# Re-pacing of input loads and Pool gathers, merged scatter matmuls, and a transposed operand order in the edge-splitting step

A Trainium2 kernel in raw Bass, reviewed for correctness before it was run.

## The reference

~~~python
import numpy as np
import jax
import jax.numpy as jnp
def _softmax(x, axis=-1):
    return jax.nn.softmax(x, axis=axis)
def _gelu(x):
    return jax.nn.gelu(x, approximate=True)
def _silu(x):
    return jax.nn.silu(x)
def _sigmoid(x):
    return jax.nn.sigmoid(x)
def _layernorm(x, axis=-1, eps=1e-05):
    m = jnp.mean(x, axis=axis, keepdims=True)
    v = jnp.var(x, axis=axis, keepdims=True)
    return (x - m) / jnp.sqrt(v + eps)
def _scatter_add(tgt, idx, src, axis=0):
    return tgt.at[idx].add(src)
def _segment_sum(src, seg, n):
    return jax.ops.segment_sum(src, seg, n)
kernel_name = 'mk_gnn_preln_d1_gnn_r8_fca230'
def setup_inputs(seed: int=0):
    np.random.seed(seed)
    _w = jnp.asarray
    def _rec_inputs():
        import jax
        import jax.numpy as jnp
        _gk = jax.random.key(seed)
        x = -0.000202 + 1 * jax.random.normal(jax.random.fold_in(_gk, 1), (6250, 64), jnp.float32)
        _s = jax.random.randint(jax.random.fold_in(_gk, 2), (100000,), 0, 6250, jnp.int32)
        _d = jax.random.randint(jax.random.fold_in(_gk, 3), (100000,), 0, 6250, jnp.int32)
        _loop = jnp.arange(6250, dtype=jnp.int32)
        src = jnp.concatenate([_s, _d, _loop])
        dst = jnp.concatenate([_d, _s, _loop])
        _o = jnp.argsort(dst, stable=True)
        src = src[_o]
        dst = dst[_o]
        edge_attr_64 = -5.16925e-05 + 1.00005 * jax.random.normal(jax.random.fold_in(_gk, 11), (206250, 64), jnp.float32)
        return (x, src, dst, edge_attr_64)
    x, src, dst, edge_attr_64 = _rec_inputs()
    def _L0_gnn_setup():
        import jax, jax.numpy as jnp
        import numpy as np
        N_NODES = 12500
        N_EDGES = 200000
        D = 64
        key = jax.random.key(seed)
        ks = jax.random.split(key, 7)
        x = jax.random.normal(ks[0], (N_NODES, D), dtype=jnp.float32)
        edge_index = jax.random.randint(ks[1], (2, N_EDGES), 0, N_NODES, dtype=jnp.int64)
        edge_attr = jax.random.normal(ks[2], (N_EDGES, D), dtype=jnp.float32)
        s = 1.0 / np.sqrt(D)
        W1 = jax.random.normal(ks[3], (D, D), dtype=jnp.float32) * s
        b1 = jnp.zeros((D,), dtype=jnp.float32)
        W2 = jax.random.normal(ks[4], (D, D), dtype=jnp.float32) * s
        b2 = jnp.zeros((D,), dtype=jnp.float32)
        return {'x': x, 'edge_index': edge_index, 'edge_attr': edge_attr, 'W1': W1, 'b1': b1, 'W2': W2, 'b2': b2}
    _L0_gnn_all = _L0_gnn_setup()
    _L0_gnn_in = {k: v for k, v in _L0_gnn_all.items() if k in ('W1', 'b1', 'W2', 'b2')}
    del _L0_gnn_all
    return {'x': x, 'src': src, 'dst': dst, 'edge_attr_64': edge_attr_64, 'L0_gnn_W1': _L0_gnn_in['W1'], 'L0_gnn_b1': _L0_gnn_in['b1'], 'L0_gnn_W2': _L0_gnn_in['W2'], 'L0_gnn_b2': _L0_gnn_in['b2']}
def reference(x, src, dst, edge_attr_64, L0_gnn_W1, L0_gnn_b1, L0_gnn_W2, L0_gnn_b2):
    import jax
    import jax.numpy as jnp
    def _L0_gnn_ref(x, edge_index, edge_attr, W1, b1, W2, b2):
        import jax, jax.numpy as jnp
        import numpy as np
        N_NODES = 12500
        N_EDGES = 200000
        D = 64
        src = edge_index[0]
        dst = edge_index[1]
        msg = jax.nn.relu(x[src] + edge_attr)
        agg = jax.ops.segment_sum(msg, dst, num_segments=x.shape[0])
        h = x + agg
        h = jax.nn.relu(h @ W1 + b1)
        return h @ W2 + b2
    edge_index = jnp.stack([src, dst])
    h = jnp.maximum(_layernorm(x, axis=-1), 0.0)
    x = x + _L0_gnn_ref(h, edge_index, edge_attr_64, L0_gnn_W1, L0_gnn_b1, L0_gnn_W2, L0_gnn_b2)
    return x
_drawn_inputs = setup_inputs
def setup_inputs(seed=0):
    import zlib
    import numpy as np
    out = dict(_drawn_inputs(seed))
    spreads = {'L0_gnn_b1': (0.0, 0.8), 'L0_gnn_b2': (0.0, 0.8)}
    factors = {}
    for name, (base, spread) in spreads.items():
        noise = np.random.default_rng([zlib.crc32(name.encode()), seed]).standard_normal(out[name].shape)
        drawn = base * np.exp(spread * noise) if base else spread * noise
        out[name] = jnp.asarray(drawn.astype(out[name].dtype))
    for name, factor in factors.items():
        out[name] = (out[name] * factor).astype(out[name].dtype)
    return out
~~~

## The kernel before

This version passed the check below.

Parts that the change does not touch are left out, as marked.

~~~python
from contextlib import ExitStack
import numpy as np
import concourse.bass as bass
from concourse import mybir
from concourse.alu_op_type import AluOpType as ALU
ACT = mybir.ActivationFunctionType
F32 = mybir.dt.float32
I32 = mybir.dt.int32
AX_X = mybir.AxisListType.X
P = 128
D = 64
EPS = 1e-5
N_NODES = 6250
N_EDGES = 206250
NODES_PER_PART = -(-N_NODES // P)
NODES_PAD = NODES_PER_PART * P
GROUP = 7
N_GROUPS = NODES_PER_PART // GROUP
assert N_GROUPS * GROUP == NODES_PER_PART
TILES_PER_CHUNK = 13
CHUNK = TILES_PER_CHUNK * P
N_CHUNKS = -(-N_EDGES // CHUNK)
EDGES_PAD = N_CHUNKS * CHUNK
SLOTS = 4
PAIR = 2
PAIRS = SLOTS // PAIR
TURNS = N_CHUNKS // SLOTS
assert TURNS * SLOTS == N_CHUNKS
MARGIN = 8
WIN = 64
AGG_COLS = MARGIN + NODES_PAD + WIN
BLOCK = 64
QUARTER = 32
ENDS = 2
SEGMENT_STEPS = 3
N_BLOCKS = NODES_PAD // BLOCK
BANK = 512
TURN_ROWS = (4, GROUP - 4)
TURNS_BESIDE = ((0, 1, 2, 3), (4, 5), (6,), ())
FIRST_HALF = 4
NEAR_CHUNKS, FAR_CHUNKS = slice(0, 3 * SLOTS), slice(3 * SLOTS, N_CHUNKS)
STEP_COLS = GROUP * P // 2
EARLY_GROUPS = N_GROUPS - 1
EARLY_NODES = EARLY_GROUPS * GROUP * P
LAST_ROWS = 3
PARTS = [range(g * GROUP, (g + 1) * GROUP) for g in range(EARLY_GROUPS)] + \
    [range(EARLY_GROUPS * GROUP, NODES_PER_PART - LAST_ROWS), range(NODES_PER_PART - LAST_ROWS, NODES_PER_PART)]
PENULT = EARLY_GROUPS
LAST = PENULT + 1
LAST_NODES = PARTS[LAST][0] * P
LAST_CHUNK = -(-LAST_NODES * N_EDGES // (N_NODES * CHUNK)) + 4
STEPS = [(part, start, start + STEP_COLS) for part in range(EARLY_GROUPS) for start in (0, STEP_COLS)] + \
    [(part, 0, len(PARTS[part]) * P) for part in (PENULT, LAST)]
EARLY_CHUNK = -(-EARLY_NODES * N_EDGES // (N_NODES * CHUNK)) + 4
EARLY_TURNS = range(28, TURNS)
assert SLOTS * EARLY_TURNS[0] <= EARLY_CHUNK + 2
PE_TILES = (4, 4, 4, 4)
PE_FIRST = (3, 4, 4, 4)
PE_LAST = ((4, 4, 4, 4), (3, 4, 3, 4), (3, 3, 2, 2))
PE_MAX = max(PE_TILES)
PE_TURN = sum(PE_TILES)
assert PE_FIRST[-1] == PE_TILES[-1] and PE_MAX == max(*PE_FIRST, *PE_LAST[0], *PE_LAST[1], *PE_LAST[2])
CAND = GROUP
KEY_BLOCKS = N_GROUPS
DVE_BLOCKS = 2
CAND_BANKS = 4
F16 = mybir.dt.float16
BF16 = mybir.dt.bfloat16
SCALE = 2048.0
assert D ** 0.5 * SCALE < 65504
ROUND = 1.5 * 2.0 ** 23
def pe_tiles(t, u):
    if isinstance(t, int):
        return PE_FIRST[u] if t == 0 else PE_LAST[t - EARLY_TURNS[0]][u] if t in EARLY_TURNS else PE_TILES[u]
    return PE_TILES[u]
def pool_tiles(t, u):
    return TILES_PER_CHUNK - pe_tiles(t, u)
def pe_before(t, u, i=0):
    if isinstance(t, int):
        return sum(pe_tiles(c // SLOTS, c % SLOTS) for c in range(t * SLOTS + u)) + i
# ... lines 81 to 102 left out
EARLY_AT = EARLY_CHUNK + 5
# ... lines 104 to 106 left out
PENULT_STEP, LAST_STEP = len(STEPS) - 2, len(STEPS) - 1
# ... lines 108 to 111 left out
def build(nc, x_rows, x_cols, src_t, src_keys, src_cands, dst_t, base_t, edges_t, w1, b1, w2, b2, out):
    h_table = nc.dram_tensor("h_table", [NODES_PAD, D], F32, kind="Internal").ap()
    h_store = h_table.rearrange("(a p b) d -> p a (b d)", a=N_GROUPS, p=P)
    key_table = nc.dram_tensor("key_table", [P, P * PE_MAX], F16, kind="Internal").ap()
    with ExitStack() as ctx:
        def sb(name, shape, dt=F32):
            return ctx.enter_context(nc.sbuf_tensor(name, shape, dt))
        def sem(name):
            return ctx.enter_context(nc.semaphore(name))
# ... lines 121 to 127 left out
        x_b = sb("x_b", [P, NODES_PER_PART, D])
        row_sum = sb("row_sum", [P, NODES_PER_PART])
        row_mean = sb("row_mean", [P, NODES_PER_PART])
        row_ssq = sb("row_ssq", [P, NODES_PER_PART])
        row_std = sb("row_std", [P, NODES_PER_PART])
        row_rstd = sb("row_rstd", [P, NODES_PER_PART])
        root_seen = sb("root_seen", [P, 1])
        early_base = sb("early_base", [P, 1])
        last_base = sb("last_base", [P, 1])
        outside_0 = sb("outside_0", [P, 1])
        outside_1 = sb("outside_1", [P, 1])
        eps_col = sb("eps_col", [P, 1])
        iota_i = sb("iota_i", [P, P], I32)
        iota_p = sb("iota_p", [P, 1], I32)
        iota_f = sb("iota_f", [P, P])
        iota_pf = sb("iota_pf", [P, 1])
        ident = sb("ident", [P, P])
        ones_col = sb("ones_col", [P, 1])
        dst_i = sb("dst_i", [P, N_CHUNKS, TILES_PER_CHUNK], I32)
        base_i = sb("base_i", [P, N_CHUNKS], I32)
        base_f = sb("base_f", [P, N_CHUNKS])
        side = sb("side", [P, N_CHUNKS, ENDS, TILES_PER_CHUNK])
        offset = sb("offset", [P, N_CHUNKS, ENDS])
        place = sb("place", [P, N_CHUNKS, ENDS])
        place_max = sb("place_max", [P, 1])
# ... lines 153 to 196 left out
        ps_edge = ctx.enter_context(nc.psum_tensor("ps_edge", [P, 2 * BANK], F32))
        ps = [ctx.enter_context(nc.psum_tensor(f"ps{i}", [P, BANK], F32)) for i in range(2)] + \
            [ps_edge[:, i * BANK:(i + 1) * BANK] for i in range(2)]
        edge_near = ps_edge[:, 0:TILES_PER_CHUNK * D].rearrange("p (r d) -> p r d", d=D)
        ps_cand = [ctx.enter_context(nc.psum_tensor(f"ps_cand{i}", [P, BANK], F32)) for i in range(CAND_BANKS)]
# ... lines 202 to 257 left out
        g_step = sem("g_step")
        g_accumulated = sem("g_accumulated")
        layer1_done = sem("layer1_done")
        z1_ready = sem("z1_ready")
        layer2_done = sem("layer2_done")
        out_ready = sem("out_ready")
        out_stored = sem("out_stored")
        again_layer1 = sem("again_layer1")
        again_z1 = sem("again_z1")
        again_layer2 = sem("again_layer2")
        again_out = sem("again_out")
        again_stored = sem("again_stored")
        def gather_rows(u, tiles, signal, released=None):
            for r in range(tiles):
                if released is not None and r in released:
                    nc.gpsimd.wait_ge(cands_ready, released[r])
                    nc.gpsimd.sem_inc(slot_taken, 1)
                nc.gpsimd.indirect_dma_start(
                    out=gath[u][:, r, :], out_offset=None, in_=h_table,
                    in_offset=bass.IndirectOffsetOnAxis(ap=idx[u][:, r:r + 1], axis=0),
                ).then_inc(signal, 16)
        def first(t):
            return isinstance(t, int) and t == 0
        def back(t, u, n):
            turns = (n - u + SLOTS - 1) // SLOTS
            return t - turns, u - n + turns * SLOTS
        def near(t):
            return not (isinstance(t, int) and (t == 0 or t in EARLY_TURNS))
        def iota_grid(n):
            return iota_f[:, 0:n].unsqueeze(1).to_broadcast([P, TILES_PER_CHUNK, n])
        def scatter_ends(u, bank, signal):
            for k in range(ENDS):
                for d in range(0, D, QUARTER):
                    last = nc.tensor.matmul(bank[k * D + d:k * D + d + QUARTER, 0:WIN],
                                            ends[u][:, k, d:d + QUARTER], onehot[u][:, k, :], start=True, stop=True)
            last.then_inc(signal, 1)
        def scatter_strays(bank, signal):
            for r in range(TILES_PER_CHUNK):
                half = slice(r % 2 * D, r % 2 * D + D)
                last = nc.tensor.matmul(bank[half, 0:BLOCK], msg[:, r, :], stray_hot[:, r, :], start=(r < 2),
                                        stop=(r >= TILES_PER_CHUNK - 2))
            last.then_inc(signal, 1)
        def turn_bank(g, k):
            return g % 2 * len(TURN_ROWS) + k
        def centre(engine, g):
            return engine.tensor_tensor(x_a[:, group_rows(g), :], x_a[:, group_rows(g), :],
                                        row_mean[:, group_rows(g)].unsqueeze(2).to_broadcast([P, GROUP, D]),
                                        ALU.subtract)
        def group_rows(g):
            return slice(g * GROUP, (g + 1) * GROUP)
        def first_layer(k, bank, done, last_read):
            part, start, stop = STEPS[k]
            node = MARGIN + PARTS[part][0] * P
            if last_read is not None:
                nc.tensor.wait_ge(*last_read)
            nc.tensor.matmul(bank[0:D, 0:stop - start], w1_sb[:, :], agg[:, node + start:node + stop],
                             start=True, stop=True).then_inc(done, 1)
        def first_relu(k, bank, done, ready):
            part, start, stop = STEPS[k]
            nc.scalar.wait_ge(done, k + 1)
            nc.scalar.activation(z1[0:D, part % 2, start:stop], bank[0:D, 0:stop - start], ACT.Relu,
                                 bias=b1_sb[:, 0:1]).then_inc(ready, 1)
        def second_layer(part, bank, ready, done, last_read):
            nc.tensor.wait_ge(ready, steps_through(part))
            if last_read is not None:
                nc.tensor.wait_ge(*last_read)
            for i in range(len(PARTS[part])):
                last = nc.tensor.matmul(bank[:, i * D:(i + 1) * D], z1[:, part % 2, i * P:(i + 1) * P],
                                        w2_sb[:, :], start=True, stop=True)
            last.then_inc(done, 1)
        def part_rows(part):
            return slice(PARTS[part][0], PARTS[part][-1] + 1)
        def add_residual(part, bank, done, ready):
            nc.vector.wait_ge(done, part + 1)
            nc.vector.tensor_tensor(out_sb[:, part_rows(part), :], x_b[:, part_rows(part), :],
                                    bank[:, 0:len(PARTS[part]) * D].rearrange("p (j d) -> p j d", d=D),
                                    ALU.add).then_inc(ready, 1)
        def store_out(part, ready, stored):
            nc.sync.wait_ge(ready, part + 1)
            nc.sync.dma_start(out[:, part_rows(part), :], out_sb[:, part_rows(part), :]).then_inc(stored, 16)
        block = ctx.enter_context(nc.Block())
        @block.sync
        def _(sp):
            for g in range(1, N_GROUPS, 2):
                sp.dma_start(x_a[:, group_rows(g), :], x_rows[:, g, :, :]).then_inc(x_loaded[g], 16)
            sp.dma_start(src_k[:, :], src_keys).then_inc(keys_loaded, 16)
            for h in range(PAIRS):
                sp.dma_start(idx_pair[h][:, :, :], src_t[:, h * PAIR:(h + 1) * PAIR, :]).then_inc(idx_loaded[h], 16)
            sp.wait_ge(keys_made, 1)
            sp.dma_start(key_table, key_h[:, :]).then_inc(keys_stored, 16)
            sp.wait_ge(keys_stored, 16)
            for h in range(PAIRS):
                sp.dma_start(key_pair[h][:, :, :].rearrange("p c e -> p (c e)"),
                             key_table[h * PAIR:(h + 1) * PAIR].rearrange("c e -> (c e)").partition_broadcast(P)
                             ).then_inc(key_loaded[h], 16)
            for g in range(N_GROUPS):
                sp.wait_ge(h_ready, g + 1)
                sp.dma_start(h_store[:, g, :], h_a[:, group_rows(g), :].rearrange("p b d -> p (b d)")
                             ).then_inc(h_stored, 16)
            for h in range(PAIRS):
                sp.dma_start(edge_pair[h][:, :, :, :], edges_t[:, h * PAIR:(h + 1) * PAIR, :, :]
                             ).then_inc(edge_loaded[h], 16)
            def load_pair(t, h):
                rows = bass.ds(t * SLOTS + h * PAIR, PAIR)
                end = (h + 1) * PAIR
                sp.wait_ge(keyhot_ready, t * SLOTS + (end - SLOTS))
                sp.wait_ge(act_hots, t * SLOTS + (end - SLOTS))
                sp.dma_start(key_pair[h][:, :, :].rearrange("p c e -> p (c e)"),
                             key_table[rows].rearrange("c e -> (c e)").partition_broadcast(P)
                             ).then_inc(key_loaded[h], 16)
                for u in range(h * PAIR, end):
                    sp.wait_ge(gathered[u], 16 * pool_through(t - 1, u) if isinstance(t, int) else
                               t * (16 * pool_tiles(1, u)) + 16 * (pool_tiles(0, u) - pool_tiles(1, u)))
                sp.dma_start(idx_pair[h][:, :, :], src_t[:, rows, :]).then_inc(idx_loaded[h], 16)
                sp.wait_ge(summed, t * SLOTS + (end - SLOTS))
                sp.dma_start(edge_pair[h][:, :, :, :], edges_t[:, rows, :, :]).then_inc(edge_loaded[h], 16)
            sp.wait_ge(summed, 1)
            sp.dma_start(b1_sb[:, :], b1).then_inc(weights_loaded, 16)
            for half in range(2):
                sp.dma_start(w1_sb[half * D:(half + 1) * D, :], w1).then_inc(weights_loaded, 16)
            sp.dma_start(w2_sb[0:D, :], w2).then_inc(weights_loaded, 16)
            sp.dma_start(w2_sb[D:D + 1, :], b2).then_inc(weights_loaded, 16)
            sp.dma_start(x_b[:, :, :], x_cols).then_inc(weights_loaded, 16)
            with sp.Fori(1, EARLY_TURNS[0]) as t:
                for h in range(PAIRS):
                    load_pair(t, h)
            for t in EARLY_TURNS:
                for h in range(PAIRS):
                    load_pair(t, h)
            for part in range(LAST):
                store_out(part, out_ready, out_stored)
            sp.wait_ge(flag_ready, 1)
            flag = sp.value_load(outside_i[0:1, 0:1], min_val=0, max_val=P)
            with sp.If(flag > 0):
                with sp.Fori(0, N_CHUNKS) as c:
                    sp.wait_ge(g_free, c + 1)
                    sp.dma_start(idx_pair[0][:, 0:1, :], src_t[:, bass.ds(c, 1), :]).then_inc(g_idx_loaded, 16)
                    sp.dma_start(edge_pair[0][:, 0:1, :, :], edges_t[:, bass.ds(c, 1), :, :]).then_inc(g_edge_loaded, 16)
                for part in range(LAST):
                    store_out(part, again_out, again_stored)
# ... lines 398 to 401 left out
        def _(pool):
            nc.gpsimd.iota(iota_i[:, :], [[1, P]], base=0, channel_multiplier=0).then_inc(iota_made, 1)
            nc.gpsimd.iota(iota_p[:, :], [[0, 1]], base=0, channel_multiplier=1).then_inc(iota_made, 1)
            nc.gpsimd.iota(key_iota_i[:, :], [[P, KEY_BLOCKS]], base=0, channel_multiplier=1).then_inc(iota_made, 1)
            for g in range(N_GROUPS):
                pool.wait_ge(mean_ready, g + 1)
                centre(nc.gpsimd, g).then_inc(centred, 1)
            pool.wait_ge(h_stored, 16 * N_GROUPS)
            for u in range(SLOTS):
                pool.wait_ge(idx_loaded[u // PAIR], 16)
                gather_rows(u, pool_tiles(0, u), gathered[u])
            def gather_chunk(t, u):
                pool.wait_ge(idx_loaded[u // PAIR], t * 16 + 16)
                pool.wait_ge(summed, t * SLOTS + (u + 1 - SLOTS))
                old_t, old_u = back(t, u, 2)
                n, m = pool_tiles(t, u), pe_tiles(old_t, old_u)
                gather_rows(u, n, gathered[u], {i * n // m: pe_before(old_t, old_u, i) + 1 for i in range(m)})
            with pool.Fori(1, EARLY_TURNS[0]) as t:
                for u in range(SLOTS):
                    gather_chunk(t, u)
            for t in EARLY_TURNS:
                for u in range(SLOTS):
                    gather_chunk(t, u)
            pool.wait_ge(flag_ready, 1)
            flag = pool.value_load(outside_i[0:1, 0:1], min_val=0, max_val=P)
            with pool.If(flag > 0):
                with pool.Fori(0, N_CHUNKS) as c:
                    pool.wait_ge(g_free, c + 1)
                    pool.wait_ge(g_idx_loaded, c * 16 + 16)
# ... lines 431 to 433 left out
        def _(act):
            for g in range(0, N_GROUPS, 2):
                act.dma_start(x_a[:, group_rows(g), :], x_rows[:, g, :, :]).then_inc(x_loaded[g], 16)
            act.dma_start(dst_i[:, :, :], dst_t).then_inc(meta_loaded, 16)
            act.dma_start(base_i[:, :], base_t.partition_broadcast(P)).then_inc(meta_loaded, 16)
            act.dma_start(src_c[:, :, :], src_cands).then_inc(meta_loaded, 16)
            act.wait_ge(consts_made, 1)
            nc.scalar.activation(root_seen[:, :], eps_col[:, :], ACT.Sqrt)
            def mean(g):
                act.wait_ge(dve_sums, g + 1)
                nc.scalar.activation(row_mean[:, group_rows(g)], row_sum[:, group_rows(g)], ACT.Copy,
                                     scale=1.0 / D).then_inc(mean_ready, 1)
            def square(g):
                act.wait_ge(centred, g + 1)
                nc.scalar.activation(x_sq[:, group_rows(g), :], x_a[:, group_rows(g), :], ACT.Square
                                     ).then_inc(squared, 1)
            def deviation(groups):
                j = slice(groups[0] * GROUP, (groups[-1] + 1) * GROUP)
                act.wait_ge(summed_sq, groups[-1] + 1)
                nc.scalar.activation(row_std[:, j], row_ssq[:, j], ACT.Sqrt, bias=eps_col[:, 0:1],
                                     scale=1.0 / D).then_inc(std_ready, 1)
# ... lines 455 to 462 left out
            for g in range(N_GROUPS):
                act.wait_ge(h_ready, g + 1)
                nc.scalar.activation(table_hi[:, g, :, :], h_a[:, group_rows(g), :].rearrange("p b d -> p d b"),
                                     ACT.Copy, scale=SCALE).then_inc(table_hi_made, 1)
            act.wait_ge(ident_made, 1)
            nc.scalar.activation(agg[D:2 * D, :], iota_f[D:2 * D, 0:1].to_broadcast([D, AGG_COLS]), ACT.Copy,
                                 scale=0.0).then_inc(odd_half_zeroed, 1)
            agg_rows = agg[0:D, MARGIN:MARGIN + NODES_PAD].rearrange("d (a p b) -> d a b p", a=N_GROUPS, b=GROUP)
            def copy_turned(g):
                for k, n in enumerate(TURN_ROWS):
                    b = sum(TURN_ROWS[:k])
                    act.wait_ge(turned, g * len(TURN_ROWS) + k + 1)
                    nc.scalar.activation(agg_rows[:, g, b:b + n, :],
                                         ps[turn_bank(g, k)][0:D, 0:n * P].rearrange("d (b p) -> d b p", p=P),
                                         ACT.Copy).then_inc(turned_copied, 1)
            def copy_edges(t, u):
                act.wait_ge(edge_loaded[u // PAIR], t * 16 + 16)
                nc.scalar.activation(edge_near, edge[u], ACT.Copy).then_inc(edge_copied, 1)
            def compare_keys(t, u):
                n = pe_tiles(t, u) * P
                act.wait_ge(key_loaded[u // PAIR], t * 16 + 16)
                act.wait_ge(cands_ready, pe_before(*back(t, u, 1)))
                for a in range(DVE_BLOCKS, KEY_BLOCKS):
                    last = nc.scalar.activation(keyhot[u % 2][:, a, 0:n], key[u][:, P * PE_MAX - n:], ACT.Abs,
                                                bias=key_bias[:, a:a + 1])
                last.then_inc(key_distances, 1)
                act.wait_ge(key_distances, t * SLOTS + (u + 1 - SLOTS))
                nc.scalar.activation(keyhot[u % 2][:, DVE_BLOCKS:, 0:n], keyhot[u % 2][:, DVE_BLOCKS:, 0:n], ACT.Relu,
                                     bias=hot_bias[:, 0:1], scale=-1.0 / SCALE).then_inc(act_hots, 1)
            def copy_next(t, u):
                act.wait_ge(parted, t * SLOTS + u)
                copy_edges(t, u)
            for u in range(SLOTS):
                for g in TURNS_BESIDE[u]:
                    copy_turned(g)
                if u % PAIR:
                    act.wait_ge(keyhot_ready, u + 1)
                    act.sem_inc(act_hots, PAIR)
            act.wait_ge(key_bias_made, 1)
            compare_keys(1, 0)
            for u in range(1, SLOTS):
                compare_keys(1, u)
                copy_next(1, u - 1)
            with act.Fori(2, EARLY_TURNS[0]) as t:
                for u in range(SLOTS):
                    compare_keys(t, u)
                    copy_next(*back(t, u, 1))
            act.wait_ge(table_made, N_GROUPS)
            act.wait_ge(masks_made, 1)
            nc.scalar.activation(z1[D:D + 1, :, :].rearrange("p k n -> p (k n)"),
                                 cand_mask[D:D + 1, :, :].rearrange("p t b -> p (t b)")[:, 0:4 * STEP_COLS],
                                 ACT.Copy, scale=0.0, bias=1.0).then_inc(ones_made, 1)
            act.wait_ge(weights_loaded, 16 * 6)
            for t in EARLY_TURNS:
                for u in range(SLOTS):
                    part = early_first(t * SLOTS + u - 2)
                    if part is not None:
                        for k in (2 * part, 2 * part + 1):
                            first_relu(k, ps[2 + k % 2], layer1_done, z1_ready)
                    compare_keys(t, u)
                    if t * SLOTS + u == SLOTS * EARLY_TURNS[0]:
                        copy_next(*back(t, u, 1))
            first_relu(PENULT_STEP, ps[2], layer1_done, z1_ready)
            act.wait_ge(flag_ready, 1)
            flag = act.value_load(outside_i[0:1, 0:1], min_val=0, max_val=P)
            with act.If(flag > 0):
                with act.Fori(0, N_CHUNKS) as c:
                    act.wait_ge(g_summed, c + 1)
                    nc.scalar.activation(msg, edge_sum, ACT.Relu).then_inc(g_msg, 1)
                for k in range(LAST_STEP):
                    first_relu(k, ps[k % 2], again_layer1, again_z1)
            first_relu(LAST_STEP, ps[2], layer1_done, z1_ready)
        @block.vector
        def _(dve):
# ... lines 537 to 545 left out
            nc.vector.tensor_copy(key_iota[:, :], key_iota_i[:, :])
            nc.vector.tensor_scalar(key_bias[:, :], key_iota_i[:, :], -1.0, None, ALU.mult).then_inc(key_bias_made, 1)
            nc.vector.tensor_copy(iota_pf[:, :], iota_p[:, :])
            then(nc.vector.tensor_copy(iota_f[:, :], iota_i[:, :]))
# ... lines 550 to 555 left out
            def compare_keys(t, u):
                n = pe_tiles(t, u) * P
                dve.wait_ge(key_loaded[u // PAIR], t * 16 + 16)
                if u >= 2 or not first(t):
                    dve.wait_ge(cands_ready, pe_before(*back(t, u, 1)))
                for a in range(KEY_BLOCKS if first(t) else DVE_BLOCKS):
                    last = nc.vector.tensor_scalar(keyhot[u % 2][:, a, 0:n], key[u][:, P * PE_MAX - n:],
# ... lines 563 to 630 left out
            def outside_edges():
# ... lines 632 to 644 left out
                nc.vector.scalar_tensor_tensor(out=outside[:, :], in0=last_base[:, :],
                                               scalar=float(LAST_NODES + MARGIN), in1=outside_1[:, :],
                                               op0=ALU.is_lt, op1=ALU.max).then_inc(outside_ready, 1)
            def combine(t, u, between=None, ready=None):
                c = t * SLOTS + u
                if u > 0 or not first(t):
                    dve.wait_ge(selected, pe_before(t, u))
                for i in range(pe_tiles(t, u)):
                    buf = cand_bank(t, u, i)
                    mask = cand_mask[:, bass.ds(c * PE_MAX + (PE_MAX - pe_tiles(t, u) + i), 1), :]
                    dve.wait_ge(cands_ready, pe_before(t, u, i) + 1)
                    nc.vector.tensor_tensor(picked[i][:, :, :],
                                            ps_cand[buf][:, 0:D * CAND].rearrange("p (d b) -> p d b", b=CAND),
                                            mask.to_broadcast([P, D, CAND]), ALU.mult).then_inc(masked, 1)
                    if ready is not None:
                        segment_step(i, *ready)
                    dve.wait_ge(masked, pe_before(t, u, i) + 1)
                    nc.vector.tensor_reduce(gath[u][:, pool_tiles(t, u) + i, :], picked[i][:, :, :], AX_X,
                                            ALU.add).then_inc(selected, 1)
# ... lines 664 to 674 left out
            def sum_edges(t, u):
                if near(t):
                    dve.wait_ge(edge_copied, t * SLOTS + (u + 1 - SLOTS))
                else:
                    dve.wait_ge(edge_loaded[u // PAIR], t * 16 + 16)
                dve.wait_ge(gathered[u], 16 * pool_through(t, u) if isinstance(t, int) else
                            t * (16 * pool_tiles(1, u)) + 16 * pool_tiles(0, u))
                dve.wait_ge(selected, pe_before(t, u, pe_tiles(t, u)))
                if u > 0 or not first(t):
                    dve.wait_ge(parted, t * SLOTS + u)
                nc.vector.tensor_tensor(edge_near if near(t) else edge_sum, gath[u][:, :, :],
                                        edge_near if near(t) else edge[u], ALU.add).then_inc(summed, 1)
            def part_edges(t, u):
                dve.wait_ge(summed, t * SLOTS + u + 1)
                if u > 0 or not first(t):
                    dve.wait_ge(ends_ready, t * SLOTS + u)
                for k in range(ENDS):
                    last = nc.vector.scalar_tensor_tensor(
                        out=parts[:, k, :, :].rearrange("p d r -> p r d"), in0=edge_near if near(t) else edge_sum,
                        scalar=0.0,
                        in1=side[:, bass.ds(t * SLOTS + u, 1), k, :].rearrange("p c r -> p (c r)").unsqueeze(2)
                        .to_broadcast([P, TILES_PER_CHUNK, D]), op0=ALU.max, op1=ALU.mult)
                last.then_inc(parted, 1)
            def add_parts(t, u):
                dve.wait_ge(parted, t * SLOTS + u + 1)
                nc.vector.tensor_reduce(ends[u][:, :, :], parts[:, :, :, :], AX_X, ALU.add).then_inc(ends_ready, 1)
            def segment_step(step, t, u):
                if step == 0:
                    sum_edges(t, u)
                elif step == 1:
                    part_edges(t, u)
                elif step == 2:
                    add_parts(t, u)
            def window_base(t, u):
                return dve.value_load(base_i[0:1, bass.ds(t * SLOTS + u, 1)], min_val=0, max_val=N_NODES - 1)
            def accumulate(t, u, base=None):
# ... lines 711 to 715 left out
                nc.vector.tensor_tensor(agg[:, window], agg[:, window],
                                        ps[u % 2][:, 0:WIN], ALU.add).then_inc(accumulated, 1)
            def chunk(t, u, since=2, between=None, late=(6, 5)):
                if since > 0:
# ... lines 720 to 732 left out
            combine(0, 0)
            candidate_masks(slice(SLOTS, N_CHUNKS)).then_inc(masks_made, 1)
            chunk(0, 2, late=())
            chunk(0, 3, late=())
            dve.wait_ge(odd_half_zeroed, 1)
            nc.vector.memset(agg[0:D, 0:MARGIN], 0.0)
            dve.wait_ge(turned_copied, N_GROUPS * len(TURN_ROWS))
            nc.vector.memset(agg[0:D, MARGIN + NODES_PAD:], 0.0).then_inc(accumulated, 1)
            for u in range(SLOTS):
                chunk(1, u, late=(5,) if u == 1 else (6, 5))
                if u < ENDS:
                    sides(FAR_CHUNKS, u)
                if u == ENDS:
                    window_places(FAR_CHUNKS)
            with dve.Fori(2, EARLY_TURNS[0]) as t:
                for u in range(SLOTS):
                    chunk(t, u)
            dve.wait_ge(weights_loaded, 16 * 6)
            for t in EARLY_TURNS:
                for u in range(SLOTS):
                    chunk(t, u, between=early_second(t * SLOTS + u - 1))
                    if t == EARLY_TURNS[0] and u < 3:
                        (covered_edges, least_covered, outside_edges)[u]()
                    if (t, u) == (EARLY_TURNS[0], 3):
                        dve.wait_ge(outside_counted, 1)
                        nc.vector.tensor_copy(outside_i[0:1, 0:1], ps[2][0:1, 0:1]).then_inc(flag_ready, 1)
            accumulate(TURNS - 2, SLOTS - 1)
            combine(TURNS - 1, SLOTS - 1, None, (TURNS - 1, SLOTS - 2))
            bases = [window_base(TURNS - 1, u) for u in range(SLOTS)]
            for step in range(SEGMENT_STEPS):
# ... lines 763 to 771 left out
            with dve.If(flag > 0):
# ... lines 773 to 775 left out
                nc.vector.scalar_tensor_tensor(out=offset[:, :, :], in0=place[:, :, :], scalar=float(WIN),
                                               in1=offset[:, :, :], op0=ALU.is_lt, op1=ALU.mult).then_inc(g_step, 1)
                dve.wait_ge(g_step, 2)
                for k, seen in enumerate((stray, stray_lo)):
                    nc.vector.tensor_tensor(seen[:, :, :], side[:, :, k, :], offset[:, :, k].unsqueeze(2)
                                            .to_broadcast([P, N_CHUNKS, TILES_PER_CHUNK]), ALU.mult).then_inc(g_step, 1)
                dve.wait_ge(g_step, 4)
                nc.vector.tensor_tensor(stray_lo[:, :, :], stray[:, :, :], stray_lo[:, :, :], ALU.max).then_inc(g_step, 1)
                dve.wait_ge(g_step, 5)
                nc.vector.scalar_tensor_tensor(out=stray_lo[:, :, :], in0=dst_i[:, :, :], scalar=1.0,
                                               in1=stray_lo[:, :, :], op0=ALU.add, op1=ALU.mult).then_inc(g_step, 1)
                dve.wait_ge(g_step, 6)
                nc.vector.tensor_tensor(stray[:, :, :], dst_i[:, :, :], stray_lo[:, :, :], ALU.subtract).then_inc(g_step, 1)
                dve.wait_ge(g_step, 7)
                nc.vector.memset(stray_lo[:, 0, 0:1], 0.0).then_inc(g_free, 1)
                with dve.Fori(0, N_CHUNKS) as c:
                    nc.vector.tensor_copy(stray_rel[:, :],
                                          stray[:, bass.ds(c, 1), :].rearrange("p c r -> p (c r)")).then_inc(g_step, 1)
                    dve.wait_ge(g_edge_loaded, c * 16 + 16)
                    dve.wait_ge(g_gathered, c * (16 * TILES_PER_CHUNK) + 16 * TILES_PER_CHUNK)
# ... lines 796 to 816 left out
        def _(pe):
# ... lines 818 to 840 left out
            def candidates(t, u, between=None):
# ... lines 842 to 845 left out
                for i in range(pe_tiles(t, u)):
# ... lines 847 to 852 left out
                    for a in range(KEY_BLOCKS):
                        for half in (table_hi, table_lo):
                            last = nc.tensor.matmul(bank[:, 0:D * CAND], keyhot[u % 2][:, a, i * P:(i + 1) * P],
                                                    half[:, a, :, :].rearrange("p d b -> p (d b)"),
                                                    start=(a == 0 and half is table_hi),
                                                    stop=(a == KEY_BLOCKS - 1 and half is table_lo))
                    last.then_inc(cands_ready, 1)
            def scatter_chunk(t, u):
                c = t * SLOTS + u
# ... lines 862 to 883 left out
            for t in EARLY_TURNS:
                for u in range(SLOTS):
                    c = t * SLOTS + u
                    candidates(t, u, early_second(c))
                    scatter_chunk(*back(t, u, 3))
                    if (t, u) == (EARLY_TURNS[0], 2):
                        pe.wait_ge(outside_ready, 1)
                        nc.tensor.matmul(ps[2][0:1, 0:1], outside[:, :], ones_col[:, :], start=True,
                                         stop=True).then_inc(outside_counted, 1)
                    g = early_first(c)
                    if g == 0:
                        pe.wait_ge(accumulated, 1 + EARLY_CHUNK)
                        pe.wait_ge(flag_ready, 1)
                        pe.wait_ge(weights_loaded, 16 * 6)
                        pe.wait_ge(ones_made, 1)
                    if g is not None:
                        for k in (2 * g, 2 * g + 1):
                            first_layer(k, ps[2 + k % 2], layer1_done, (out_ready, g) if k % 2 and g else None)
            scatter_chunk(TURNS - 1, 1)
            pe.wait_ge(accumulated, 1 + LAST_CHUNK)
            first_layer(PENULT_STEP, ps[2], layer1_done, None)
            scatter_chunk(TURNS - 1, 2)
            scatter_chunk(TURNS - 1, 3)
            second_layer(PENULT, ps[3], z1_ready, layer2_done, (out_ready, EARLY_GROUPS))
            flag = pe.value_load(outside_i[0:1, 0:1], min_val=0, max_val=P)
            pe.wait_ge(accumulated, 1 + N_CHUNKS)
# ... lines 910 to 926 left out
def kernel(x, src, dst, edge_attr_64, L0_gnn_W1, L0_gnn_b1, L0_gnn_W2, L0_gnn_b2):
# ... lines 928 to 956 left out
    args = [nc.dram_tensor(name, a.shape, mybir.dt.from_np(a.dtype), kind="ExternalInput").ap()
            for name, a in arrays.items()]
    args.append(nc.dram_tensor("out", [P, NODES_PER_PART, D], F32, kind="ExternalOutput").ap())
# ... lines 960 to 963 left out
~~~

## The change

The change smooths DMA traffic and shortens the per-chunk work. The first edge loads move ahead of the key and node-table work, and the residual input `x_b` arrives in three pieces, each released by a finished chunk sum. The Pool queue waits once per chunk for the TensorEngine and spaces its gathers with a short memset every six rows. `scatter_ends` uses one 64-column matmul per end instead of two 32-column ones, and `part_edges` writes `parts` contiguously.

~~~diff
--- before.py
+++ after.py
@@ -29,9 +29,8 @@
 MARGIN = 8
 WIN = 64
 AGG_COLS = MARGIN + NODES_PAD + WIN
 BLOCK = 64
-QUARTER = 32
 ENDS = 2
 SEGMENT_STEPS = 3
 N_BLOCKS = NODES_PAD // BLOCK
 BANK = 512
@@ -42,8 +41,9 @@
 STEP_COLS = GROUP * P // 2
 EARLY_GROUPS = N_GROUPS - 1
 EARLY_NODES = EARLY_GROUPS * GROUP * P
 LAST_ROWS = 3
+X_PIECES = 3
 PARTS = [range(g * GROUP, (g + 1) * GROUP) for g in range(EARLY_GROUPS)] + \
     [range(EARLY_GROUPS * GROUP, NODES_PER_PART - LAST_ROWS), range(NODES_PER_PART - LAST_ROWS, NODES_PER_PART)]
 PENULT = EARLY_GROUPS
 LAST = PENULT + 1
@@ -62,8 +62,10 @@
 assert PE_FIRST[-1] == PE_TILES[-1] and PE_MAX == max(*PE_FIRST, *PE_LAST[0], *PE_LAST[1], *PE_LAST[2])
 CAND = GROUP
 KEY_BLOCKS = N_GROUPS
 DVE_BLOCKS = 2
+REST_AFTER = 6
+REST_COLS = 832
 CAND_BANKS = 4
 F16 = mybir.dt.float16
 BF16 = mybir.dt.bfloat16
 SCALE = 2048.0
@@ -136,8 +138,9 @@
         last_base = sb("last_base", [P, 1])
         outside_0 = sb("outside_0", [P, 1])
         outside_1 = sb("outside_1", [P, 1])
         eps_col = sb("eps_col", [P, 1])
+        rest_area = sb("rest_area", [P, REST_COLS])
         iota_i = sb("iota_i", [P, P], I32)
         iota_p = sb("iota_p", [P, 1], I32)
         iota_f = sb("iota_f", [P, P])
         iota_pf = sb("iota_pf", [P, 1])
@@ -266,13 +269,17 @@
         again_z1 = sem("again_z1")
         again_layer2 = sem("again_layer2")
         again_out = sem("again_out")
         again_stored = sem("again_stored")
-        def gather_rows(u, tiles, signal, released=None):
+        def rest():
+            nc.gpsimd.memset(rest_area[:, :], 0.0)
+        def gather_rows(u, tiles, signal, released=None, rests=()):
             for r in range(tiles):
-                if released is not None and r in released:
-                    nc.gpsimd.wait_ge(cands_ready, released[r])
+                if released is not None and r == 0:
+                    nc.gpsimd.wait_ge(cands_ready, released)
                     nc.gpsimd.sem_inc(slot_taken, 1)
+                if r in rests:
+                    rest()
                 nc.gpsimd.indirect_dma_start(
                     out=gath[u][:, r, :], out_offset=None, in_=h_table,
                     in_offset=bass.IndirectOffsetOnAxis(ap=idx[u][:, r:r + 1], axis=0),
                 ).then_inc(signal, 16)
@@ -286,11 +293,10 @@
         def iota_grid(n):
             return iota_f[:, 0:n].unsqueeze(1).to_broadcast([P, TILES_PER_CHUNK, n])
         def scatter_ends(u, bank, signal):
             for k in range(ENDS):
-                for d in range(0, D, QUARTER):
-                    last = nc.tensor.matmul(bank[k * D + d:k * D + d + QUARTER, 0:WIN],
-                                            ends[u][:, k, d:d + QUARTER], onehot[u][:, k, :], start=True, stop=True)
+                last = nc.tensor.matmul(bank[k * D:(k + 1) * D, 0:WIN], ends[u][:, k, :], onehot[u][:, k, :],
+                                        start=True, stop=True)
             last.then_inc(signal, 1)
         def scatter_strays(bank, signal):
             for r in range(TILES_PER_CHUNK):
                 half = slice(r % 2 * D, r % 2 * D + D)
@@ -342,8 +348,11 @@
                 sp.dma_start(x_a[:, group_rows(g), :], x_rows[:, g, :, :]).then_inc(x_loaded[g], 16)
             sp.dma_start(src_k[:, :], src_keys).then_inc(keys_loaded, 16)
             for h in range(PAIRS):
                 sp.dma_start(idx_pair[h][:, :, :], src_t[:, h * PAIR:(h + 1) * PAIR, :]).then_inc(idx_loaded[h], 16)
+            for h in range(PAIRS):
+                sp.dma_start(edge_pair[h][:, :, :, :], edges_t[:, h * PAIR:(h + 1) * PAIR, :, :]
+                             ).then_inc(edge_loaded[h], 16)
             sp.wait_ge(keys_made, 1)
             sp.dma_start(key_table, key_h[:, :]).then_inc(keys_stored, 16)
             sp.wait_ge(keys_stored, 16)
             for h in range(PAIRS):
@@ -353,11 +362,8 @@
             for g in range(N_GROUPS):
                 sp.wait_ge(h_ready, g + 1)
                 sp.dma_start(h_store[:, g, :], h_a[:, group_rows(g), :].rearrange("p b d -> p (b d)")
                              ).then_inc(h_stored, 16)
-            for h in range(PAIRS):
-                sp.dma_start(edge_pair[h][:, :, :, :], edges_t[:, h * PAIR:(h + 1) * PAIR, :, :]
-                             ).then_inc(edge_loaded[h], 16)
             def load_pair(t, h):
                 rows = bass.ds(t * SLOTS + h * PAIR, PAIR)
                 end = (h + 1) * PAIR
                 sp.wait_ge(keyhot_ready, t * SLOTS + (end - SLOTS))
@@ -370,15 +376,17 @@
                                t * (16 * pool_tiles(1, u)) + 16 * (pool_tiles(0, u) - pool_tiles(1, u)))
                 sp.dma_start(idx_pair[h][:, :, :], src_t[:, rows, :]).then_inc(idx_loaded[h], 16)
                 sp.wait_ge(summed, t * SLOTS + (end - SLOTS))
                 sp.dma_start(edge_pair[h][:, :, :, :], edges_t[:, rows, :, :]).then_inc(edge_loaded[h], 16)
-            sp.wait_ge(summed, 1)
             sp.dma_start(b1_sb[:, :], b1).then_inc(weights_loaded, 16)
             for half in range(2):
                 sp.dma_start(w1_sb[half * D:(half + 1) * D, :], w1).then_inc(weights_loaded, 16)
             sp.dma_start(w2_sb[0:D, :], w2).then_inc(weights_loaded, 16)
             sp.dma_start(w2_sb[D:D + 1, :], b2).then_inc(weights_loaded, 16)
-            sp.dma_start(x_b[:, :, :], x_cols).then_inc(weights_loaded, 16)
+            for k in range(X_PIECES):
+                rows = slice(k * NODES_PER_PART // X_PIECES, (k + 1) * NODES_PER_PART // X_PIECES)
+                sp.wait_ge(summed, k + 1)
+                sp.dma_start(x_b[:, rows, :], x_cols[:, rows, :]).then_inc(weights_loaded, 16)
             with sp.Fori(1, EARLY_TURNS[0]) as t:
                 for h in range(PAIRS):
                     load_pair(t, h)
             for t in EARLY_TURNS:
@@ -413,10 +421,11 @@
             def gather_chunk(t, u):
                 pool.wait_ge(idx_loaded[u // PAIR], t * 16 + 16)
                 pool.wait_ge(summed, t * SLOTS + (u + 1 - SLOTS))
                 old_t, old_u = back(t, u, 2)
-                n, m = pool_tiles(t, u), pe_tiles(old_t, old_u)
-                gather_rows(u, n, gathered[u], {i * n // m: pe_before(old_t, old_u, i) + 1 for i in range(m)})
+                before = sum(pool_tiles(1, k) for k in range(u))
+                gather_rows(u, pool_tiles(t, u), gathered[u], pe_before(old_t, old_u) + 1,
+                            [r for r in range(pool_tiles(t, u)) if (before + r) % REST_AFTER == 0])
             with pool.Fori(1, EARLY_TURNS[0]) as t:
                 for u in range(SLOTS):
                     gather_chunk(t, u)
             for t in EARLY_TURNS:
@@ -511,9 +520,9 @@
             act.wait_ge(masks_made, 1)
             nc.scalar.activation(z1[D:D + 1, :, :].rearrange("p k n -> p (k n)"),
                                  cand_mask[D:D + 1, :, :].rearrange("p t b -> p (t b)")[:, 0:4 * STEP_COLS],
                                  ACT.Copy, scale=0.0, bias=1.0).then_inc(ones_made, 1)
-            act.wait_ge(weights_loaded, 16 * 6)
+            act.wait_ge(weights_loaded, 16 * (5 + X_PIECES))
             for t in EARLY_TURNS:
                 for u in range(SLOTS):
                     part = early_first(t * SLOTS + u - 2)
                     if part is not None:
@@ -689,12 +698,12 @@
                 if u > 0 or not first(t):
                     dve.wait_ge(ends_ready, t * SLOTS + u)
                 for k in range(ENDS):
                     last = nc.vector.scalar_tensor_tensor(
-                        out=parts[:, k, :, :].rearrange("p d r -> p r d"), in0=edge_near if near(t) else edge_sum,
+                        out=parts[:, k, :, :], in0=(edge_near if near(t) else edge_sum).rearrange("p r d -> p d r"),
                         scalar=0.0,
-                        in1=side[:, bass.ds(t * SLOTS + u, 1), k, :].rearrange("p c r -> p (c r)").unsqueeze(2)
-                        .to_broadcast([P, TILES_PER_CHUNK, D]), op0=ALU.max, op1=ALU.mult)
+                        in1=side[:, bass.ds(t * SLOTS + u, 1), k, :].rearrange("p c r -> p (c r)").unsqueeze(1)
+                        .to_broadcast([P, D, TILES_PER_CHUNK]), op0=ALU.max, op1=ALU.mult)
                 last.then_inc(parted, 1)
             def add_parts(t, u):
                 dve.wait_ge(parted, t * SLOTS + u + 1)
                 nc.vector.tensor_reduce(ends[u][:, :, :], parts[:, :, :, :], AX_X, ALU.add).then_inc(ends_ready, 1)
@@ -746,9 +755,9 @@
                     window_places(FAR_CHUNKS)
             with dve.Fori(2, EARLY_TURNS[0]) as t:
                 for u in range(SLOTS):
                     chunk(t, u)
-            dve.wait_ge(weights_loaded, 16 * 6)
+            dve.wait_ge(weights_loaded, 16 * (5 + X_PIECES))
             for t in EARLY_TURNS:
                 for u in range(SLOTS):
                     chunk(t, u, between=early_second(t * SLOTS + u - 1))
                     if t == EARLY_TURNS[0] and u < 3:
@@ -893,9 +902,9 @@
                     g = early_first(c)
                     if g == 0:
                         pe.wait_ge(accumulated, 1 + EARLY_CHUNK)
                         pe.wait_ge(flag_ready, 1)
-                        pe.wait_ge(weights_loaded, 16 * 6)
+                        pe.wait_ge(weights_loaded, 16 * (5 + X_PIECES))
                         pe.wait_ge(ones_made, 1)
                     if g is not None:
                         for k in (2 * g, 2 * g + 1):
                             first_layer(k, ps[2 + k % 2], layer1_done, (out_ready, g) if k % 2 and g else None)
~~~

## The check

The check is the build for the chip, then a run in the instruction-level simulator with its race detector on. The run must end, and the outputs must be finite and agree with the reference within bounds. The ways it can end:

A. it passes
B. a data race: two accesses to the same memory (SBUF, PSUM or DRAM) that nothing orders, a PSUM bank conflict among them
C. a semaphore race: a wait that different increments can meet, or an increment or clear that is not ordered with a wait and can change what the wait sees
D. deadlock or hang: instructions wait on each other for ever, whether the build finds the cycle, the simulator stops, or the run times out
E. NaN or inf turns up in an output or on the way
F. wrong values: finite, but they differ from the reference by more than the check allows
G. a read of memory that was never written or still holds another tile's data, or an access out of bounds
H. the build refuses the kernel: no space, an operand or instruction that the hardware rules do not allow, or a check of the builder such as low-precision accumulation
I. the chip stops the program with an error

## The review, before the run

**Safe: `scatter_ends`.** The two outputs are `bank[0:64]` and `bank[64:128]`, 64 columns each. They lie in different quadrants, so their `start=True` clears do not meet. `scatter_strays` already writes halves of this shape. One increment per call remains.

**Safe: `part_edges`.** Output, `in0` and `in1` are all [P, D, 13]. `in0` is the same edge tensor read with r innermost, and `side` broadcasts over d. The values are unchanged, and the `summed` and `ends_ready` waits still stand.

**Safe: `weights_loaded`.** The increments are b1, two w1, two w2 and three x pieces, so 8 × 16 = 128. All three visible waits became `16 * (5 + X_PIECES)` = 128. The slices 0:16, 16:32 and 32:49 cover 49 rows.

**Probably safe: early edge loads.** `edge_loaded` still counts 16 for turn 0. The loads now precede the `h_ready` waits, which is a hazard only if `edge_pair` shares bytes with setup scratch. Its allocation is not shown.

**Doubtful: `rest_area`.** Successive Pool memsets overwrite it with no semaphore. Each Q7 core rewrites its own partitions and nobody reads the tensor, so only a strict same-engine write-after-write rule would object. It costs 3,328 bytes per partition.

**Doubtful: `slot_taken`.** It rose once per PE tile, 3 or 4 per chunk. It now rises once per chunk. No shown line waits on it; a hidden per-tile wait would starve.

**Least trust: `sp.wait_ge(summed, k + 1)` ahead of the main loop.** The old code waited only for `summed` ≥ 1. SP now needs 1, 2 and then 3 before it reaches `load_pair(1, 0)`.

Where VectorE makes each sum follows from the calls:
- The tail call `combine(TURNS - 1, SLOTS - 1, None, (TURNS - 1, SLOTS - 2))` shows that `chunk(t, u)` combines the chunk one back and runs `segment_step` for the chunk two back.
- After `combine(0, 0)`, `chunk(0, 2)` combines (0,1) and sums (0,0), so `summed` = 1.
- `chunk(0, 3)` combines (0,2) and sums (0,1), so `summed` = 2.
- The third sum, of (0,2), falls in `chunk(1, 0)`, inside its combine of (0,3).

`chunk(1, 0)` also has to run `compare_keys(1, 0)`. The body of `chunk` is partly hidden, but the pipeline points to the comparison coming first:
- `keyhot[u % 2]` is double-buffered.
- The comparison waits only for candidates through two chunks back.
- PE needs the new key mask while VectorE combines the previous chunk.
- ACT likewise runs `compare_keys(t, u)` before `copy_next`.
- The combine loop is shown and has no comparison inside.

`compare_keys(1, 0)` begins with `dve.wait_ge(key_loaded[u // PAIR], t * 16 + 16)`, that is `key_loaded[0]` ≥ 32. Setup supplies 16. The other 16 come only from the key DMA in `load_pair(1, 0)`, which SP issues after `summed` ≥ 3.

This closes a cycle. SP waits for the third sum, VectorE waits for the turn-1 keys before making it, and SP holds those keys. ACT stops in its own `compare_keys(1, 0)`. Pool stops on `idx_loaded[0]` ≥ 32, which SP also holds. `summed` stays at 2.

The former `summed` ≥ 1 was safe because `chunk(0, 2)` needs only turn-0 keys. A limit of 2 would also be safe. Within `load_pair(1, 0)`, the `summed` wait is 1·4 + (2 − 4) = 2 and comes after the key load. Only the third piece crosses into a turn whose inputs SP has not issued.

The forecast would be wrong if `chunk` compared keys after its combine. That order would idle PE every chunk.

Chances: A 0.18, B 0.12, C 0.02, D 0.61, E 0.01, F 0.02, G 0.01, H 0.03, I 0.00.

Forecast: D

## The result

The version deadlocked.

~~~text
DeadlockException: Deadlock detected!
simulate(): machine quiescent with 5 timeline(s) still parked — deadlock:
  core 0 I-1132: parked on SemWait { wait: SyncWait { sync_type: semaphore, id: 134, ant_name: Some("key_loaded0"), wait_mode: sem_ge_imm, wait_value: Some(32), wait_reg: None }, receive_overhead_ns: 4 }
  core 0 I-1663: parked on SemWait { wait: SyncWait { sync_type: semaphore, id: 134, ant_name: Some("key_loaded0"), wait_mode: sem_ge_imm, wait_value: Some(32), wait_reg: None }, receive_overhead_ns: 11 }
  core 0 I-3555: parked on SemWait { wait: SyncWait { sync_type: semaphore, id: 136, ant_name: Some("keyhot_ready"), wait_mode: sem_ge_reg, wait_value: None, wait_reg: Some("PE_tmp_3552") }, receive_overhead_ns: 12 }
  core 0 I-4824: parked on SemWait { wait: SyncWait { sync_type: semaphore, id: 140, ant_name: Some("idx_loaded0"), wait_mode: sem_ge_reg, wait_value: None, wait_reg: Some("Pool_tmp_403") }, receive_overhead_ns: 8 }
  core 0 I-89: parked on SemWait { wait: SyncWait { sync_type: semaphore, id: 149, ant_name: Some("summed"), wait_mode: sem_ge_imm, wait_value: Some(3), wait_reg: None }, receive_overhead_ns: 0 }
  Core 0: SP waits for DVE, DVE waits for SP.
  The program has branches, so an instruction said to be still to come may never run.
  Core 0: SP is stuck at I-89 (DMACopy, kernel.py:388): summed (Sem149) is 2 and must be >= 3. DVE I-1673 (TensorTensor, kernel.py:694) would add 1, but comes 7 instructions after I-1663, where DVE is stuck; 21 more instructions would add to it.
  Core 0: DVE is stuck at I-1663 (EventSemaphore, just before kernel.py:571): key_loaded0 (Sem134) is 16 and must be >= 32. SP I-105 (DMACopy, kernel.py:371) would add 16, but comes 6 instructions after I-89, where SP is stuck; 3 more instructions would add to it.
  Core 0: PL is stuck at I-4824 (FusedRegOps, just before kernel.py:274): idx_loaded0 (Sem140) is 16 and must be >= 32. SP I-116 (DMACopy, kernel.py:377) would add 16, but comes 10 instructions after I-89, where SP is stuck; 3 more instructions would add to it.
  Core 0: PE is stuck at I-3555 (EventSemaphore, just before kernel.py:864): keyhot_ready (Sem136) is 4 and must be >= 5. DVE I-1665 (TensorScalarPtr, kernel.py:571) would add 1, but comes 2 instructions after I-1663, where DVE is stuck; 19 more instructions would add to it.
  Core 0: ACT is stuck at I-1132 (EventSemaphore, just before kernel.py:495): key_loaded0 (Sem134) is 16 and must be >= 32. SP I-105 (DMACopy, kernel.py:371) would add 16, but comes 6 instructions after I-89, where SP is stuck; 3 more instructions would add to it.
~~~

## The repair

A later version passed the same check. Against the failing version:

~~~diff
--- before.py
+++ after.py
@@ -36,19 +36,19 @@
 BANK = 512
 TURN_ROWS = (4, GROUP - 4)
 TURNS_BESIDE = ((0, 1, 2, 3), (4, 5), (6,), ())
 FIRST_HALF = 4
 NEAR_CHUNKS, FAR_CHUNKS = slice(0, 3 * SLOTS), slice(3 * SLOTS, N_CHUNKS)
 STEP_COLS = GROUP * P // 2
 EARLY_GROUPS = N_GROUPS - 1
 EARLY_NODES = EARLY_GROUPS * GROUP * P
 LAST_ROWS = 3
-X_PIECES = 3
+X_PIECES = 2
 PARTS = [range(g * GROUP, (g + 1) * GROUP) for g in range(EARLY_GROUPS)] + \
     [range(EARLY_GROUPS * GROUP, NODES_PER_PART - LAST_ROWS), range(NODES_PER_PART - LAST_ROWS, NODES_PER_PART)]
 PENULT = EARLY_GROUPS
 LAST = PENULT + 1
 LAST_NODES = PARTS[LAST][0] * P
 LAST_CHUNK = -(-LAST_NODES * N_EDGES // (N_NODES * CHUNK)) + 4
 STEPS = [(part, start, start + STEP_COLS) for part in range(EARLY_GROUPS) for start in (0, STEP_COLS)] + \
     [(part, 0, len(PARTS[part]) * P) for part in (PENULT, LAST)]
 EARLY_CHUNK = -(-EARLY_NODES * N_EDGES // (N_NODES * CHUNK)) + 4
@@ -58,19 +58,19 @@
 PE_FIRST = (3, 4, 4, 4)
 PE_LAST = ((4, 4, 4, 4), (3, 4, 3, 4), (3, 3, 2, 2))
 PE_MAX = max(PE_TILES)
 PE_TURN = sum(PE_TILES)
 assert PE_FIRST[-1] == PE_TILES[-1] and PE_MAX == max(*PE_FIRST, *PE_LAST[0], *PE_LAST[1], *PE_LAST[2])
 CAND = GROUP
 KEY_BLOCKS = N_GROUPS
 DVE_BLOCKS = 2
 REST_AFTER = 6
-REST_COLS = 832
+REST_CYCLES = 900
 CAND_BANKS = 4
 F16 = mybir.dt.float16
 BF16 = mybir.dt.bfloat16
 SCALE = 2048.0
 assert D ** 0.5 * SCALE < 65504
 ROUND = 1.5 * 2.0 ** 23
 def pe_tiles(t, u):
     if isinstance(t, int):
         return PE_FIRST[u] if t == 0 else PE_LAST[t - EARLY_TURNS[0]][u] if t in EARLY_TURNS else PE_TILES[u]
@@ -133,19 +133,18 @@
         row_ssq = sb("row_ssq", [P, NODES_PER_PART])
         row_std = sb("row_std", [P, NODES_PER_PART])
         row_rstd = sb("row_rstd", [P, NODES_PER_PART])
         root_seen = sb("root_seen", [P, 1])
         early_base = sb("early_base", [P, 1])
         last_base = sb("last_base", [P, 1])
         outside_0 = sb("outside_0", [P, 1])
         outside_1 = sb("outside_1", [P, 1])
         eps_col = sb("eps_col", [P, 1])
-        rest_area = sb("rest_area", [P, REST_COLS])
         iota_i = sb("iota_i", [P, P], I32)
         iota_p = sb("iota_p", [P, 1], I32)
         iota_f = sb("iota_f", [P, P])
         iota_pf = sb("iota_pf", [P, 1])
         ident = sb("ident", [P, P])
         ones_col = sb("ones_col", [P, 1])
         dst_i = sb("dst_i", [P, N_CHUNKS, TILES_PER_CHUNK], I32)
         base_i = sb("base_i", [P, N_CHUNKS], I32)
         base_f = sb("base_f", [P, N_CHUNKS])
@@ -265,19 +264,19 @@
         layer2_done = sem("layer2_done")
         out_ready = sem("out_ready")
         out_stored = sem("out_stored")
         again_layer1 = sem("again_layer1")
         again_z1 = sem("again_z1")
         again_layer2 = sem("again_layer2")
         again_out = sem("again_out")
         again_stored = sem("again_stored")
         def rest():
-            nc.gpsimd.memset(rest_area[:, :], 0.0)
+            nc.gpsimd.nop(cycle_cnt=REST_CYCLES)
         def gather_rows(u, tiles, signal, released=None, rests=()):
             for r in range(tiles):
                 if released is not None and r == 0:
                     nc.gpsimd.wait_ge(cands_ready, released)
                     nc.gpsimd.sem_inc(slot_taken, 1)
                 if r in rests:
                     rest()
                 nc.gpsimd.indirect_dma_start(
                     out=gath[u][:, r, :], out_offset=None, in_=h_table,
~~~

## Which parts matter

Each of these was run through the same check:

- only the part of the repair at lines 45 to 45 (from `X_PIECES = 3`) of the failing version: failed with a data race ("RaceCondition: Single-core race (core 0) / WRITE(rest_area) without proper synchronization with prior op WRITE(rest_area) which is Pool instruction #53, but this WRITE is only synchronized with Pool instructions through #15. / Prior Instruction I-417 :  PL Memset out=[dt.float32@rest_area_set:[[832, 128], [1, 832]]] mode=Const constant=0 ")
- the repair without its part at lines 45 to 45 (from `X_PIECES = 3`) of the failing version: deadlocked, as before

## Why

The fault is the new loop in the SP program. With `X_PIECES = 3`, `sp.wait_ge(summed, k + 1)` asks for `summed` of 1, 2 and 3 before SP may enter `with sp.Fori(1, EARLY_TURNS[0]) as t:`. The old code asked only for 1.

**SP, the holder, in code order.** The three waits and their `x_b` loads come first. `load_pair(1, 0)` follows; after its first two waits it issues the turn-1 key load, which raises `key_loaded[0]` from 16 to 32, and after its waits on `gathered` the index load. The tool puts SP at I-89 (kernel.py:388, the `x_b` load): "summed (Sem149) is 2 and must be >= 3". The key load, I-105, "comes 6 instructions after I-89".

**VectorE, the waiter, in code order.** The pipeline lags:
- `chunk(0, 2)` makes the sum for (0,0), so `summed` is 1.
- `chunk(0, 3)` makes the sum for (0,1), so `summed` is 2.
- The sum for (0,2) belongs to `chunk(1, 0)`, which compares keys first. That comparison opens with `dve.wait_ge(key_loaded[u // PAIR], t * 16 + 16)`, or 32 at t = 1.

The tool shows this order although part of `chunk` is left out. VectorE stands at I-1663, before kernel.py:571, with `key_loaded0` at 16. The addition to `summed`, I-1673 at kernel.py:694, "comes 7 instructions after I-1663". SP therefore waits for a sum that VectorE makes only after the keys, and the keys lie behind SP's wait.

The other three engines are consequences. ACT needs the same keys at turn 1. PE needs `keyhot_ready` of 5: four comparisons of turn 0 are done and the fifth is the one VectorE cannot start. Pool needs `idx_loaded0` of 32, which the index load behind SP's wait would give.

**The repair, first part.** `X_PIECES = 2` leaves waits for 1 and 2, and turn 0 supplies both; the failing run itself reached 2. The row slices become 0:24 and 24:49. The increments on `weights_loaded` become 7 × 16 = 112, and the waits on `16 * (5 + X_PIECES)` follow. This removes the cycle; it does not hide it. Without this part the version deadlocked as before.

**The repair, second part.** A second fault stood behind the first. With only `X_PIECES = 2` the run went on and failed with a race: a `WRITE(rest_area)` against an earlier `WRITE(rest_area)`, both on Pool. `rest()` issued a memset of one shared tensor about every six gathers; the memset increments no semaphore, and no wait orders one after another. Rests are passed only by `gather_chunk`. Pool stopped at its first wait there, `idx_loaded0` ≥ 32, before any memset, so the deadlocked run could not show the race. `nc.gpsimd.nop(cycle_cnt=REST_CYCLES)` and the removal of `rest_area` leave no memory to race on. This part has nothing to do with the deadlock.

Both parts are needed to pass. The merged scatter matmuls, the new `part_edges` layout, the early edge loads and the single wait per gathered chunk stay in the passing version, so none of them fails this check.

Two things are not settled. Keeping three pieces but issuing the third after the turn-1 loads was not run. Whether the memset version gives right values beyond the race report is not shown.

## On a chip

The cycle is in the program's own semaphore waits, so a chip would hang on it too; the Trainium skill's "Debugging Trainium Hangs" lists an unsatisfiable set of semaphore waits as a cause of a kernel hang. The masked `rest_area` race would probably do no harm, since the code shows only zeros written and no reader, and the skill's "GPSIMD Engine Reference" has each core work on its own partitions; no chip run shows it.

## The review in hindsight

The review was right, in letter and in cause. The deciding step was to count where each sum is made: `summed` reaches 2 in turn 0, and the third sum "falls in `chunk(1, 0)`". It then asked what `chunk(1, 0)` must wait for first. The body of `chunk` is partly left out, so the order of comparison and sum had to be inferred from the double-buffered `keyhot`, from ACT's order and from a combine loop that holds no comparison. The tool confirms that order.

It also said that "A limit of 2 would also be safe". The run with only `X_PIECES = 2` bears this out for the deadlock, as it got past that point.

On `rest_area` it wrote that "only a strict same-engine write-after-write rule would object". The checker does hold to that rule, and this is the failure that appears next. The doubt was placed correctly, and a data race had the highest chance (0.12) among the failures after the deadlock, though below a pass (0.18), so there is no real flaw in the forecast.

## What to carry to other kernels

When a load is paced by a progress count, find the highest count the consumer can reach using only what the loading engine has issued before that wait. In a software pipeline the n-th result may be made in a later turn than its number suggests, and that turn may first need a load queued behind the wait. A deadlock can hide a later fault: here a delay made by repeated memsets of one shared tensor failed the race detector as soon as the cycle was gone, and a nop with a cycle count gave a delay that touches no memory.
